# A change to a kernel

A Trainium2 kernel in raw Bass. Each change is traced through the code before it is run; then its result is given, and at the end why.

## The inputs

From the reference program:

~~~python
kernel_name = 'mk_seq_preln_d1_jaxref_r4_f01435'
_drawn_inputs = setup_inputs
def setup_inputs(seed: int=0):
    np.random.seed(seed)
    _w = jnp.asarray
    def _L0_attn_setup():
        import jax, jax.numpy as jnp
        import numpy as np
        BLOCK_H = 32
        BLOCK_W = 32
        N_FEAT = 1024
        K_FEAT = 1024
        key = jax.random.key(seed)
        k1, k2, k3 = jax.random.split(key, 3)
        data = jax.random.normal(k1, (4, 256, K_FEAT), dtype=jnp.float32)
        weight = jax.random.normal(k2, (N_FEAT, K_FEAT), dtype=jnp.float32) * 0.02
        nb, kb = (N_FEAT // BLOCK_H, K_FEAT // BLOCK_W)
        block_pattern = jax.random.randint(k3, (nb, kb), 0, 2, dtype=jnp.int32)
        mask = jnp.repeat(jnp.repeat(block_pattern, BLOCK_H, axis=0), BLOCK_W, axis=1)
        return {'data': data, 'weight': weight, 'mask': mask}
    _L0_attn_in = _L0_attn_setup()
    def _L0_ffn_setup():
        import jax, jax.numpy as jnp
        import numpy as np
        TOP_K = 2
        key = jax.random.key(seed)
        k0, k1, k2 = jax.random.split(key, 3)
        B, S, D, H, E = (4, 512, 1024, 1024, 8)
        sc = 1.0 / np.sqrt(D).astype(np.float32)
        x = jax.random.normal(k0, (B, S, D), dtype=jnp.float32)
        W_gate = jax.random.normal(k1, (D, E), dtype=jnp.float32) * sc
        b_gate = jnp.zeros((E,), dtype=jnp.float32)
        W_e = jax.random.normal(k2, (E, D, H), dtype=jnp.float32) * sc
        b_e = jnp.zeros((E, H), dtype=jnp.float32)
        return {'x': x, 'W_gate': W_gate, 'b_gate': b_gate, 'W_e': W_e, 'b_e': b_e}
    _L0_ffn_in = _L0_ffn_setup()
    _d = {'L0_attn_data': _L0_attn_in['data'], 'L0_attn_weight': _L0_attn_in['weight'], 'L0_attn_mask': _L0_attn_in['mask'], 'L0_ffn_W_gate': _L0_ffn_in['W_gate'], 'L0_ffn_b_gate': _L0_ffn_in['b_gate'], 'L0_ffn_W_e': _L0_ffn_in['W_e'], 'L0_ffn_b_e': _L0_ffn_in['b_e']}
    _x0 = _d['L0_attn_data']
    _d['L0_attn_data'] = jax.random.normal(jax.random.fold_in(jax.random.key(seed), 1), (4, 512, 1024), dtype=_x0.dtype)
    del _x0
    return _d
def setup_inputs(seed=0):
    import zlib
    import numpy as np
    out = dict(_drawn_inputs(seed))
    spreads = {'L0_ffn_b_gate': (0.0, 0.1), 'L0_ffn_b_e': (0.0, 0.1)}
    factors = {}
    for name, (base, spread) in spreads.items():
        noise = np.random.default_rng([zlib.crc32(name.encode()), seed]).standard_normal(out[name].shape)
        drawn = base * np.exp(spread * noise) if base else spread * noise
        out[name] = jnp.asarray(drawn.astype(out[name].dtype))
    for name, factor in factors.items():
        out[name] = (out[name] * factor).astype(out[name].dtype)
    return out
~~~

## The kernel

This version passes the check below. Parts that the changes do not touch are left out, as marked.

~~~python
from contextlib import ExitStack
import concourse.bass as bass
from concourse import mybir
F32 = mybir.dt.float32
F32R = mybir.dt.float32r
F16 = mybir.dt.float16
BF16 = mybir.dt.bfloat16
I32 = mybir.dt.int32
U16 = mybir.dt.uint16
ALU = mybir.AluOpType
ACT = mybir.ActivationFunctionType
AX = mybir.AxisListType
P = 128
EPS = 1e-5
TOP_K = 2
HI, LO = 0, 1
PASSES = [(HI, HI), (HI, LO), (LO, HI)]
# ... lines 18 to 21 left out
def build(nc, data, weight, w_gate, b_gate, w_e, b_e, data_t, weight_t, mask_blocks, out):
    N_TOK, D = data.shape
    N_EXP, _, H = w_e.shape
    KT = D // P
    NB = N_TOK // P
    HALF = 512
    NH = H // HALF
    NT = D // P
    SUB = 32
    NSUB = D // SUB
    JB = N_TOK // P
# ... lines 33 to 37 left out
    FIRST = 4
# ... lines 39 to 41 left out
    SURE = N_BLOCKS - 3
    FEW = 16
    assert (SNAP + 1) * P * TOP_K >= EARLY * P * N_EXP and SNAP < NB - 3
    assert TAIL < SURE and N_EXP % 2 == 0 and JB == 2 * N_EXP
    assert D == 1024 and H == D and weight.shape == (D, D) and NC == P and N_EXP == 8
    HD = D // 2
    N_QUART = 4
    QUARTER = D // N_QUART
# ... lines 50 to 55 stand in the diff
        x2_planes = nc.dram_tensor("x2_planes", (N_TOK, 2 * D), U16, kind="Internal").ap()
        cursor = [(nc.sbuf_base + 63) // 64 * 64]
        def at(name, shape, dt, offset):
            return nc.alloc_sbuf_tensor_at(name, shape, dt, offset=offset)
        def sb(name, shape, dt):
            size = 1
            for s in shape[1:]:
                size *= s
            size *= 2 if dt == F16 else 4
            t = at(name, shape, dt, cursor[0])
            cursor[0] += (size + 31) // 32 * 32
            return t
# ... lines 68 to 70 left out
        w_stage = at("w_stage", [P, NT, D], F32, slot_base)
# ... lines 72 to 74 left out
        wT = at("wT", [P, 2, KT, DG], F32R, slot_base + slot_bytes)
        cursor[0] += 2 * KT * GC * 4
        w3 = at("w3", [P, 3, KT, H], BF16, slot_base)
        raw_offset = cursor[0]
        raw = sb("raw", [P, 2, H], F32)
        bias_offset = cursor[0]
        planes = [at("planes_even", [P, 2, D], U16, raw_offset), at("planes_odd", [P, 2, D], U16, bias_offset + H * 4)]
        bias_slot = sb("bias_slot", [P, 2, H], F32)
        xb = sb("xb", [P, 2, D], F32)
        xr_offset = cursor[0]
        xr = sb("xr", [P, 2, D], F32)
# ... lines 86 to 92 stand in the diff
        tri = sb("tri", [P, P], F16)
        ones16 = sb("ones16", [P, P], F16)
# ... lines 95 to 105 left out
        diagonal = sb("diagonal", [P, NSUB], F32)
        fold = diagonal[:, 0:2 * N_EXP]
        off_group = sb("off_group", [P, P // SUB], F32)
        block_sum = sb("block_sum", [P, KT], F32)
        row_sum = sb("row_sum", [P, NT], F32)
# ... lines 111 to 119 stand in the diff
        foldedT = sb("foldedT", [P, QUARTER], F32)
        blocks_k = sb("blocks_k", [P, KT, NSUB], BF16)
        blocks_n = sb("blocks_n", [P, KT, P // SUB], F16)
# ... lines 123 to 131 left out
        cursor[0] = end
# ... lines 133 to 184 left out
        place = sb("place", [P, 1], F32)
# ... lines 186 to 188 left out
        end, cursor[0] = cursor[0], xr_offset
# ... lines 190 to 232 left out
        def rows_of(b, cols=slice(0, D)):
            return (rows_a[:, cols], rows_b[:, cols], x2[:, 0, cols], x2[:, 1, cols])[ring_of(b)]
        def resid(t, cols=slice(0, D)):
            if t < FIRST:
                return w_stage[:, 2 + t, cols]
            return (xr[:, 0, cols], x2T[:].rearrange("p k t -> p (k t)")[:, cols], xr[:, 1, cols])[t % 3]
# ... lines 239 to 249 stand in the diff
            return ctx.enter_context(nc.psum_tensor(name, shape, dt))
        psT = ps("psT", [P, 2, KT, P])
        psOG = ps("psOG", [P, NH + 1, HALF])
        psO = psOG[:, 0:NH, :]
        psG = psOG[:, NH, :]
        psS = ps("psS", [P, HALF])
        psN = psS[:, 0:2 * N_EXP].rearrange("p (a e) -> p a e", e=N_EXP)
        psF = psS[:, 0:QUARTER]
        psU = psG[:, 256:512]
        def psB(c):
            at_col = 256 + NSUB * (c // 2)
            return (psG, psS)[c % 2][:, at_col:at_col + NSUB]
# ... lines 262 to 265 left out
        def acc(t, n):
            if t >= FIRST and n == 1:
                return sides
            if t in (1, 2):
                return psT[:, t - 1, n * KT // 2:(n + 1) * KT // 2, :].rearrange("p k t -> p (k t)")
            return psO[:, n, :]
# ... lines 272 to 278 left out
        psL4 = psT[:, 1, KT // 2, 0:2 * N_EXP * FIRST].rearrange("p (t a) -> p t a", t=FIRST)
        psQ = psT[:, 1, 0, :]
        def sem(name):
            return ctx.enter_context(nc.semaphore(name))
        def even_odd(name):
            return [sem(name + "_even"), sem(name + "_odd")]
        s_first, s_const, s_vconst = sem("s_first"), sem("s_const"), sem("s_vconst")
        s_wg, s_bg = sem("s_wg"), sem("s_bg")
        s_spare = sem("s_spare")
        s_w = [sem(f"s_w{r}") for r in range(NT)]
# ... lines 289 to 294 stand in the diff
        l_xr, l_x1 = ([sem(f"{n}_{i}") for i in range(3)] for n in ("l_xr", "l_x1"))
        l_w0 = [sem(f"l_w0_{kt}") for kt in range(KT)]
        l_x2, l_add = (even_odd(n) for n in ("l_x2", "l_add"))
        l_gather = [sem(f"l_gather{i}") for i in range(3)]
        l_planes_in = even_odd("l_planes_in")
        c_sum, c_blocks, c_blocks_n, c_wlo = sem("c_sum"), sem("c_blocks"), sem("c_blocks_n"), sem("c_wlo")
        c_spread, c_spread_n, c_repeat = sem("c_spread"), sem("c_spread_n"), sem("c_repeat")
        c_masked, c_whi, c_rows = sem("c_masked"), sem("c_whi"), sem("c_rows")
# ... lines 303 to 308 stand in the diff
        c_prep, c_part, c_fold, c_gw = sem("c_prep"), sem("c_part"), sem("c_fold"), sem("c_gw")
        c_fold_out, c_unfold = sem("c_fold_out"), sem("c_unfold")
        c_gate, c_gated, c_logit = sem("c_gate"), sem("c_gated"), sem("c_logit")
        c_gate_hi, c_gate_lo, c_open, c_zero = sem("c_gate_hi"), sem("c_gate_lo"), sem("c_open"), sem("c_zero")
        c_top, c_pos, c_hot, c_ids, c_queue = sem("c_top"), sem("c_pos"), sem("c_hot"), sem("c_ids"), sem("c_queue")
        c_tab_d, c_tab_p = sem("c_tab_d"), sem("c_tab_p")
        c_hi0, c_lo0, c_split = sem("c_hi0"), sem("c_lo0"), sem("c_split")
        c_turn, c_rhi, c_rlo, c_half = sem("c_turn"), sem("c_rhi"), sem("c_rlo"), sem("c_half")
        c_out, c_seed, c_bits = sem("c_out"), sem("c_seed"), sem("c_bits")
        c_first, c_pick = sem("c_first"), sem("c_pick")
        c_pace = sem("c_pace")
        l_tail = [sem(f"l_tail{i}") for i in range(N_BLOCKS - SURE)]
        c_w3, c_x3 = sem("c_w3"), sem("c_x3")
# ... lines 322 to 349 left out
        def landed(b):
# ... lines 351 to 362 left out
        assert [b for b in range(TAIL) if by_dma(b)] == list(range(5, 5 + 2 * N_TURNS, 2))
# ... lines 364 to 367 left out
        def x_side(t):
            return psT[:, 0, :, :] if t == NB else raw_t(t).rearrange("p (k t) -> p k t", t=P)
# ... lines 370 to 374 left out
        PAIR = NT // NH
# ... lines 376 to 383 stand in the diff
                elif t >= 8:
                    eng.wait_ge(c_xlo, t - 1)
                landed = l_x0[t] if t < FIRST + 2 else l_x[t % 2]
                eng.dma_start(raw_t(t), data_t[t]).then_inc(landed, 16)
            def load_rows(t):
                if t < FIRST:
                    eng.wait_ge(c_wlo, 3 + t)
# ... lines 391 to 393 left out
                landed = l_xr0[t] if t < FIRST else l_xr[t % 3]
                eng.dma_start(resid(t), data[t * P:(t + 1) * P, :]).then_inc(landed, 16)
            def load_mask(c):
                eng.dma_start(mask_stage[:, c, :], mask_blocks[c * P:(c + 1) * P, :]).then_inc(s_m[c], 16)
            def load_wt(c):
                eng.dma_start(w_stage[:, c, :], weight_t[c * P:(c + 1) * P, :]).then_inc(s_w[c], 16)
            def load_w(r):
                eng.wait_ge(c_sum, r + 1)
                eng.dma_start(row_stage[:, r, :], weight[r * P:(r + 1) * P, :]).then_inc(s_r[r], 16)
# ... lines 403 to 410 left out
                eng.dma_start(x2_rows[t * P:(t + 1) * P, :], x2[:, t % 2, :]).then_inc(l_x2[t % 2], 16)
# ... lines 412 to 430 stand in the diff
            load_rows(3)
            load_x(4)
            eng.dma_start(bg[:], b_gate.partition_broadcast(P)).then_inc(s_bg, 16)
            load_rows(4)
            load_x(5)
# ... lines 436 to 449 left out
            def expert_of(place):
                return eng.value_load(expert_at[0:1, place:place + 1], min_val=0, max_val=N_EXP - 1)
# ... lines 452 to 457 stand in the diff
                if FIRST + 3 <= i + 1 < NB:
# ... lines 459 to 503 left out
        def _(eng):
            def one_pass(i, psum, p, moving, seeded=False):
                a, b = PASSES[i]
                for kt in range(KT):
                    last = eng.matmul(psum, xT[:, p, a, kt, :], moving(b, kt), start=(i == 0 and kt == 0 and not seeded),
                                      stop=(i == len(PASSES) - 1 and kt == KT - 1), skip_group_check=seeded)
                return last
            def products(psum, p, moving, seeded=False):
                for i in range(len(PASSES)):
                    last = one_pass(i, psum, p, moving, seeded)
                return last
            def w_half(n):
                return lambda part, kt: wT[:, part, kt, n * HALF:(n + 1) * HALF]
            def spread_k(c):
                eng.wait_ge(c_blocks, c + 1)
# ... lines 519 to 530 stand in the diff
                last.then_inc(c_spread_n, 1)
# ... lines 532 to 547 stand in the diff
                chunk(1, c, t)
            def sides_pass(i, p):
                part_x, part_w = PASSES[i]
                for kt in range(KT):
                    done = i == len(PASSES) - 1 and kt == KT - 1
                    eng.matmul(psO[:, 1, 0:SIDE], xT[:, p, part_x, kt, :], wT[:, part_w, kt, HALF:HALF + SIDE],
                               start=False, stop=done, skip_group_check=True)
                    last = eng.matmul(psR, xT[:, p, part_x, kt, :], wT[:, part_w, kt, HALF + SIDE:DG],
# ... lines 556 to 560 left out
            def project_pass(t, n, i):
                if n == 0 and i == 0:
                    eng.wait_ge(c_xhi, t + 1)
                if n == 0 and i == 2:
                    eng.wait_ge(c_xlo, t + 1)
                if i == 0 and t == FIRST - 1:
                    eng.wait_ge(c_res, n + 1)
                if i == 0 and t >= FIRST:
                    eng.wait_ge(c_sown, NH * (t - FIRST) + n + 1)
                if i == 0 and t >= FIRST and n == 1:
                    eng.wait_ge(c_gate_lo, 1)
                if t >= FIRST and n == 1:
                    last = sides_pass(i, t % 2)
                else:
                    last = one_pass(i, acc(t, n), t % 2, w_half(n), t >= FIRST)
                if i == len(PASSES) - 1:
                    last.then_inc(c_mm, 1)
# ... lines 578 to 580 left out
            def enqueue(t):
# ... lines 582 to 584 left out
                for e in range(N_EXP):
                    last = eng.matmul(psQ[:, e * JB:(e + 1) * JB], row_hot[:, e, :], blk_tok[:, e, :],
# ... lines 587 to 591 left out
            def fold_w(r):
                if r == 0:
                    eng.wait_ge(s_wg, 16)
                eng.wait_ge(c_rows, r + 1)
                for q in range(N_QUART):
                    last = eng.matmul(psF[32 * q:32 * q + N_EXP, :], wg[:, r, :], row_stage[:, r, q * QUARTER:(q + 1) * QUARTER],
                                      start=(r == 0), stop=(r == NT - 1))
                if r == NT - 1:
                    last.then_inc(c_fold, 1)
            def row_of_sums(n):
                eng.wait_ge(c_diag, PAIR * (n + 1))
                eng.wait_ge(c_res, NH + n + 1)
                eng.matmul(psT[:, 0, PAIR * n:PAIR * (n + 1), :].rearrange("p r n -> p (r n)"), ones[:],
                           diagonals[:, PAIR * n:PAIR * (n + 1), :].rearrange("p r n -> p (r n)"),
                           start=True, stop=True).then_inc(c_sums, 1)
# ... lines 607 to 684 stand in the diff
                eng.matmul(psN4[:, 0, :], tri[:], chosen_all, start=True, stop=False, skip_group_check=True)
# ... lines 686 to 688 left out
                for s in range(FIRST):
                    last = eng.matmul(psN4[:, 1, 0:N_EXP], ones16[:], chosen4[:, s, :], start=(s == 0), stop=(s == FIRST - 1),
                                      skip_group_check=True)
                last.then_inc(c_pos, 1)
            def positions(t):
                g = group_of(t)
                eng.wait_ge(c_top, TOP * (g - 1) + 10)
# ... lines 696 to 742 stand in the diff
            project_pass(5, 0, 0)
            project_pass(5, 0, 1)
            positions_first()
            project_pass(5, 0, 2)
            project_pass(5, 1, 0)
            enqueue(0)
            project_pass(5, 1, 1)
# ... lines 750 to 770 left out
            def transpose_rows(b):
# ... lines 772 to 780 left out
                for kt in range(KT):
                    place = psT[:, turn_bank(b), kt, :]
                    rows = rows_of(b, slice(kt * P, (kt + 1) * P))
# ... lines 784 to 834 left out
            for b in range(EARLY, SURE):
# ... lines 836 to 841 left out
                for n in range(NH):
                    cols = slice(n * HALF, (n + 1) * HALF)
                    eng.wait_ge(c_seed, NH * b + n + 1)
                    moving = lambda part, kt: slots[:, bass.ds(s, 1), part, kt, cols].rearrange("p a n -> p (a n)")
                    for i in range(len(PASSES)):
                        if n == 0 and i == len(PASSES) - 1:
                            eng.wait_ge(c_rlo, b)
                        last = one_pass(i, psO[:, n, :], b % 2, moving, True)
# ... lines 850 to 852 left out
            def column_pass(i, n, b):
                piece_x, piece_w = TERMS[i]
                width = eng.shape_register(0)
                for kt in range(KT):
                    last = eng.matmul(result(b, n).shape_from_register(width), x3[b - SURE][:, piece_x, kt, :],
# ... lines 858 to 863 left out
            for b in range(SURE, N_BLOCKS):
                eng.move_shape([eng.shape_register(0)], [[(1, columns[b - SURE])]])
                for n in range(NH):
                    eng.wait_ge(c_seed, NH * b + n + 1)
                    for i in range(len(TERMS)):
                        if n == 0 and i in X3_READY:
                            eng.wait_ge(c_x3, X3 * (b - SURE) + X3_READY[i])
                        last = column_pass(i, n, b)
                    last.then_inc(c_half, 1)
        @block.scalar
        def _(eng):
            def x_hi(t):
                if t == NB:
                    eng.wait_ge(c_t1, 1)
                elif t < FIRST + 2:
                    eng.wait_ge(l_x0[t], 16)
                else:
                    eng.wait_ge(l_x[t % 2], 16 * ((t - FIRST) // 2))
# ... lines 882 to 887 stand in the diff
                    eng.wait_ge(c_sum, c)
                eng.activation(rows_a[:], mask_stage[:, c, :], ACT.Copy, accum_out=block_sum[:, c:c + 1]).then_inc(c_sum, 1)
                eng.wait_ge(c_sum, c + 1)
# ... lines 891 to 899 stand in the diff
                else:
# ... lines 901 to 907 left out
                eng.activation(junk(t), resid(t), ACT.Copy, scale=-1.0 / D, accum_out=minus_mean1[:, t:t + 1]).then_inc(c_mean1, 1)
# ... lines 909 to 917 left out
            def sum_diagonal(r):
                eng.wait_ge(c_rows, r + 1)
                eng.activation(diagonals[:, r, :], ident[:], ACT.Copy, scale=row_sum[:, r:r + 1]).then_inc(c_diag, 1)
# ... lines 921 to 923 left out
            def fold_out():
                eng.wait_ge(c_fold, 1)
                eng.activation(foldedT[:], psF, ACT.Copy).then_inc(c_fold_out, 1)
            def seed_mean(t, n):
                if n == 0:
                    eng.wait_ge(c_srow, 1)
                    eng.wait_ge(c_mean1, t + 1)
                eng.wait_ge(c_res, NH * (t - 1) + n + 1)
                if n == 1:
                    eng.wait_ge(c_zero, t - FIRST + 1)
                own_row = sum_row[:, n * HALF:(n + 1) * HALF]
                eng.activation(acc(t, n), two_sides(own_row) if n == 1 else own_row, ACT.Copy,
                               scale=minus_mean1[:, t:t + 1]).then_inc(c_sown, 1)
# ... lines 937 to 957 stand in the diff
                eng.wait_ge(c_rs2, RS2 * (t + 1))
                eng.activation(x2[:, t % 2, :], resid(t), ACT.Identity,
                               bias=shift2[:, t:t + 1], scale=inverse2[:, t:t + 1]).then_inc(c_ln2, 1)
            eng.wait_ge(c_prep, 1)
# ... lines 962 to 977 stand in the diff
            w_hi(5)
            block_sums(7)
            w_hi(6)
# ... lines 981 to 993 stand in the diff
            square1(2)
            sum_diagonal(5)
            mean1(3)
            square1(3)
# ... lines 998 to 1020 stand in the diff
            square1(6)
# ... lines 1022 to 1024 left out
            x_hi(6)
            split_planes(3)
            seed_mean(5, 1)
# ... lines 1028 to 1044 left out
            def seed_half(b, slot, n):
                cols = slice(n * HALF, (n + 1) * HALF)
# ... lines 1047 to 1181 left out
        def _(eng):
# ... lines 1183 to 1195 left out
            def stats2_half(t, n):
# ... lines 1197 to 1202 left out
                eng.bn_stats(st[:, n, :], resid(t, slice(n * HD, (n + 1) * HD))).then_inc(c_st2, 1)
            def stats2(t):
                if t >= 2:
# ... lines 1206 to 1211 stand in the diff
                                  ALU.subtract).then_inc(c_xlo, 1)
            def residual(t, n):
                cols = slice(n * HALF, (n + 1) * HALF)
                if n == 0:
                    eng.wait_ge(c_rs1, RS1 * (t + 1))
                eng.wait_ge(c_mm, NH * t + n + 1)
                rows = two_sides(resid(t, cols)) if t >= FIRST and n == 1 else resid(t, cols)
                eng.scalar_tensor_tensor(rows, acc(t, n), kept[:, t:t + 1], rows, ALU.mult, ALU.add).then_inc(c_res, 1)
            def correct(t, n):
                cols = slice(n * HALF, (n + 1) * HALF)
                if n == 0:
                    eng.wait_ge(c_srow, 1)
                    eng.wait_ge(c_shift, t + 1)
                eng.wait_ge(c_res, NH * t + n + 1)
                eng.scalar_tensor_tensor(resid(t, cols), sum_row[:, cols], shift1[:, t:t + 1], resid(t, cols),
                                         ALU.mult, ALU.add).then_inc(c_cor, 1)
# ... lines 1228 to 1418 left out
            def early_tokens():
                eng.wait_ge(c_ids, SNAP + 1)
                eng.tensor_tensor(first_queue[:], psQ.rearrange("p (e j) -> p j e", j=JB)[:, 0:EARLY, :],
                                  first[:].unsqueeze(1).to_broadcast([P, EARLY, N_EXP]), ALU.mult).then_inc(c_pick, 1)
# ... lines 1423 to 1426 left out
            def split_chunk(e, kt):
# ... lines 1428 to 1430 left out
                eng.tensor_copy(slots[:, e % 2, HI, kt, :], raw[:, kt % 2, :]).then_inc(c_split, 1)
                eng.wait_ge(c_split, c + 1)
# ... lines 1433 to 1444 stand in the diff
                eng.tensor_tensor(blocks_n[:], block_sum[:].unsqueeze(2).to_broadcast([P, KT, P // SUB]),
                                  off_group[:].unsqueeze(1).to_broadcast([P, KT, P // SUB]), ALU.is_gt).then_inc(c_blocks_n, 1)
            def gate_columns():
                eng.wait_ge(s_wg, 16)
                eng.tensor_reduce(wg_part[:], wg[:].rearrange("p k e -> p e k"), AX.X, ALU.add).then_inc(c_part, 1)
                eng.tensor_copy(gates[:, :, 0:N_EXP], wg[:]).then_inc(c_gw, 1)
            def fold_parts():
                eng.wait_ge(c_unfold, 1)
                folded = psU.rearrange("p (c q x) -> p q c x", q=N_QUART, x=32)[:, :, :, 0:N_EXP]
                eng.tensor_copy(gates[:, :, N_EXP:2 * N_EXP].rearrange("p (q c) e -> p q c e", q=N_QUART), folded).then_inc(c_gw, 1)
                eng.wait_ge(c_gw, 3)
                eng.tensor_reduce(fold_part[:], gates[:, :, N_EXP:2 * N_EXP].rearrange("p k e -> p e k"), AX.X, ALU.add).then_inc(c_part, 1)
            def fold_centre():
                eng.wait_ge(c_unfold, 2)
                eng.tensor_copy(wg_sum[:], psW).then_inc(c_gw, 1)
                eng.wait_ge(c_part, 2)
                eng.scalar_tensor_tensor(gates[:, :, N_EXP:2 * N_EXP], psV.unsqueeze(1).to_broadcast([P, KT, N_EXP]), -1.0 / D,
                                         gates[:, :, N_EXP:2 * N_EXP], ALU.mult, ALU.add).then_inc(c_gw, 1)
            def gate_lo():
                eng.wait_ge(c_gate_hi, 1)
                eng.tensor_tensor(wT[:, LO, :, D:DG], gates[:, :, 0:GC], wT[:, HI, :, D:DG].bitcast(F32), ALU.subtract).then_inc(c_gate_lo, 1)
            def open_zero():
# ... lines 1467 to 1473 stand in the diff
                eng.wait_ge(s_r[r], 16)
                rows = row_stage[:, r, :].rearrange("p (g s) -> p g s", s=SUB)
                keep = psD[:, r * NSUB:(r + 1) * NSUB].unsqueeze(2).to_broadcast([P, NSUB, SUB])
# ... lines 1477 to 1537 stand in the diff
            stats2_half(2, 0)
# ... lines 1539 to 1543 left out
            residual(4, 0)
# ... lines 1545 to 1717 left out
        def _(eng):
# ... lines 1719 to 1777 left out
            def gather_rows(b):
                if by_dma(b):
# ... lines 1780 to 1785 left out
                    else:
                        eng.wait_ge(*landed(b - 2))
# ... lines 1788 to 1795 left out
                known = (SNAP + 1) * P if b < EARLY else N_TOK
# ... lines 1797 to 1802 stand in the diff
            inverse_std1(4)
# ... lines 1804 to 1880 left out
def kernel(**inputs):
# ... lines 1882 to 1885 left out
    B, S, D = inputs["L0_attn_data"].shape
# ... lines 1887 to 1906 left out
~~~

## The check

Each version is built for the chip and then run in the instruction-level simulator with its race detector on. The run must end, and the outputs must be finite and agree with the reference within bounds. A version can fail by a data race, a semaphore race, a deadlock, NaN or inf, wrong values, a read of memory that it has not written, or a refusal by the build. The simulator fills memory that was never written with NaN and refuses most reads of bytes that still belong to an earlier tile. The race detector takes semaphore waits and drains, with what follows from them, as order. Queue order serves between TensorE's matmuls and transposes, except in the row-tile case below; on another engine it does not order a compute instruction's write after an earlier compute instruction's read, whatever the distance. It also counts as data races, when nothing orders them, two engines on one PSUM bank and 32-partition quadrant, reads included; two matmuls from different row tiles of one tiling mode into one bank and quadrant; and two Pool instructions in which different Q7 cores both read or both write the same 16 partitions, the cores being counted from each operand's start partition. A wait on an engine's compute instruction covers its earlier compute instructions. Most reads of SBUF or PSUM bytes last written under another tensor's name are refused, padding included.

## Change 1, to the kernel above

~~~diff
--- before.py
+++ after.py
@@ -50,6 +50,8 @@
     GC = 2 * N_EXP
     DG = D + GC
     SIDE = HALF // 2
+    TRIO = 3
+    SEEN = 2
     ctx = ExitStack()
     with ctx:
         x2_rows = nc.dram_tensor("x2_rows", (N_TOK, D), F32, kind="Internal").ap()
@@ -86,7 +88,9 @@
         x3 = [at("x3_0", [P, 3, KT, P], BF16, slot_base + 6 * KT * H), at("x3_1", [P, 3, KT, P], BF16, slot_base + 6 * KT * H + 6 * D),
               at("x3_2", [P, 3, KT, P], BF16, cursor[0])]
         xT = sb("xT", [P, 2, 2, KT, P], F32R)
+        x2_offset = cursor[0]
         x2 = sb("x2", [P, 2, D], F32)
+        xT_third = at("xT_third", [P, 2, KT, P], F32R, x2_offset)
         x2T = sb("x2T", [P, KT, P], F32)
         ident = sb("ident", [P, P], F32)
         group = sb("group", [P, P], BF16)
@@ -111,9 +115,9 @@
         routing_offset = cursor[0]
         row_hot = sb("row_hot", [P, N_EXP, P], F16)
         gates = sb("gates", [P, KT, 32], F32)
-        gated = sb("gated", [P, P], F32)
         ones = sb("ones", [P, P], F32)
-        assert cursor[0] == routing_offset + D * 4
+        assert cursor[0] <= routing_offset + D * 4
+        cursor[0] = routing_offset + D * 4
         rows_b_offset = cursor[0]
         rows_b = sb("rows_b", [P, D], F32)
         end, cursor[0] = cursor[0], rows_b_offset
@@ -239,11 +243,18 @@
         def uses_of(ring, t):
             return len([u for u in range(FIRST, t) if u % 3 == ring])
         def raw_t(t):
-            place = {2: 0, 3: 1, 4: 6, 5: 7}.get(t)
+            if t == 2:
+                return bias_slot[:, 0, :]
+            place = {3: 1, 4: 0, 5: 7}.get(t)
             return xb[:, t % 2, :] if place is None else w_stage[:, place, :]
+        def x_parts(t):
+            return xT_third[:] if t == 2 else xT[:, t % 2]
+        def steps(c, n):
+            return NH * c + n + 1 if c < SEEN else SEEN * (NH - 1) + c + 1
         spread = row_hot[:].rearrange("p e r -> p (e r)").rearrange("p (r q) -> p r q", q=P)
         sum_row = raw[:, 1, :]
         diagonals = bias_slot[:, 1, :].rearrange("p (r n) -> p r n", n=P)
+        gated = bias_slot[:, 1, 0:FIRST * P]
         def tok_col(b):
             return tok_early[:, b:b + 1] if b < EARLY else tok_of[:, b - EARLY:b - EARLY + 1]
         def ps(name, shape, dt=F32):
@@ -289,6 +300,7 @@
         s_m = [sem(f"s_m{r}") for r in range(NT)]
         l_x, l_raw, l_bias = (even_odd(n) for n in ("l_x", "l_raw", "l_bias"))
         l_x0 = [sem(f"l_x0_{t}") for t in range(FIRST + 2)]
+        l_x_first = [sem(f"l_x_first_{t}") for t in range(TRIO)]
         l_xr0 = [sem(f"l_xr0_{t}") for t in range(FIRST)]
         l_x1f = sem("l_x1f")
         s_r = [sem(f"s_r{r}") for r in range(NT)]
@@ -303,6 +315,7 @@
         c_diag, c_sums, c_srow = sem("c_diag"), sem("c_sums"), sem("c_srow")
         c_cor, c_sown, c_shift = sem("c_cor"), sem("c_sown"), sem("c_shift")
         c_top4, c_place = sem("c_top4"), sem("c_place")
+        c_xhi_first, c_xlo_first = ([sem(f"{n}_{t}") for t in range(TRIO)] for n in ("c_xhi_first", "c_xlo_first"))
         c_mean1, c_sq1, c_t1, c_xhi, c_xlo = sem("c_mean1"), sem("c_sq1"), sem("c_t1"), sem("c_xhi"), sem("c_xlo")
         c_mm, c_res, c_st2, c_ln2 = sem("c_mm"), sem("c_res"), sem("c_st2"), sem("c_ln2")
         c_rs1, c_rs2 = sem("c_rs1"), sem("c_rs2")
@@ -376,8 +389,8 @@
         @block.sync
         def _(eng):
             def load_x(t):
-                if t in (2, 3, 4, 5):
-                    eng.wait_ge(c_wlo, {2: 1, 3: 2, 4: 7, 5: 8}[t])
+                if t in (3, 4, 5):
+                    eng.wait_ge(c_wlo, {3: 2, 4: 1, 5: 8}[t])
                 elif t in (6, 7):
                     eng.wait_ge(c_xlo, t - 5)
                     eng.wait_ge(c_gate, t - 5)
@@ -412,19 +425,32 @@
             def store_planes(t):
                 eng.wait_ge(c_planes, t + 1)
                 eng.dma_start(x2_planes[t * P:(t + 1) * P, :], planes[t % 2][:].rearrange("p h d -> p (h d)")).then_inc(l_planes[t % 2], 16)
-            for c in range(KT):
+            def load_x_part(t, cols, landed):
+                eng.dma_start(raw_t(t)[:, cols], data_t[t, :, cols]).then_inc(landed, 16)
+            seen, rest = slice(0, SEEN * P), slice(SEEN * P, D)
+            load_mask(0)
+            load_wt(0)
+            load_x_part(0, seen, l_x_first[0])
+            load_mask(1)
+            for t in range(1, TRIO):
+                load_x_part(t, seen, l_x_first[t])
+            load_wt(1)
+            load_mask(2)
+            load_wt(2)
+            for t in range(TRIO):
+                load_x_part(t, rest, l_x0[t])
+            for c in range(SEEN + 1, KT):
                 load_mask(c)
                 load_wt(c)
-                if c < 2:
-                    load_x(c)
-            load_x(2)
+            load_w(0)
+            load_w(1)
+            load_w(2)
             load_rows(0)
-            load_w(0)
+            load_w(3)
+            load_w(4)
+            load_x(3)
             load_rows(1)
             eng.dma_start(wg[:], w_gate.rearrange("p (k e) -> p k e", e=N_EXP)).then_inc(s_wg, 16)
-            for r in range(1, 5):
-                load_w(r)
-            load_x(3)
             for r in range(5, NT):
                 load_w(r)
             load_rows(2)
@@ -452,6 +478,8 @@
             def w_rows(expert, kt):
                 return w_e[bass.ds(expert, 1), kt * P:(kt + 1) * P, :].rearrange("a p h -> (a p) h")
             def load_bias(place, expert):
+                if place == 0:
+                    eng.wait_ge(c_gate, TRIO)
                 eng.dma_start(bias_slot[:, place % 2, :],
                               b_e[bass.ds(expert, 1), :].rearrange("a h -> (a h)").partition_broadcast(P)).then_inc(l_bias[place % 2], 16)
             for i in range(FIRST, NB + 1):
@@ -519,12 +547,12 @@
                 if c == 1:
                     eng.wait_ge(s_vconst, NVCONST)
                 if c >= 2:
-                    eng.wait_ge(c_masked, c - 1)
+                    eng.wait_ge(c_masked, steps(c - 2, NH - 1))
                 eng.matmul(psB(c), group[:], blocks_k[:, c, :], start=True, stop=True).then_inc(c_spread, 1)
             def spread_n():
                 eng.wait_ge(c_repeat, 1)
                 eng.wait_ge(c_blocks_n, 1)
-                eng.wait_ge(c_masked, KT - 1)
+                eng.wait_ge(c_masked, steps(KT - 2, NH - 1))
                 for r in range(NT):
                     last = eng.matmul(psD[:, r * NSUB:(r + 1) * NSUB], spread[:, r, :], blocks_n[:].rearrange("p c g -> p (c g)"),
                                       start=True, stop=True)
@@ -532,16 +560,23 @@
             def chunk(i, c, t):
                 part_x, part_w = PASSES[i]
                 for n in range(NH):
-                    mm = eng.matmul(acc(t, n), xT[:, t, part_x, c, :], wT[:, part_w, c, n * HALF:(n + 1) * HALF],
+                    if i == 0:
+                        eng.wait_ge(c_whi, steps(c, n))
+                    mm = eng.matmul(acc(t, n), x_parts(t)[:, part_x, c, :], wT[:, part_w, c, n * HALF:(n + 1) * HALF],
                                     start=(i == 0 and c == 0), stop=(i == 1 and c == KT - 1))
                     if i == 1 and c == KT - 1:
                         mm.then_inc(c_mm, 1)
             def chunk_hh(c, t):
-                eng.wait_ge(c_whi, c + 1)
-                eng.wait_ge(c_xhi, t + 1)
+                if c < SEEN:
+                    eng.wait_ge(c_xhi_first[t], 1)
+                else:
+                    eng.wait_ge(c_xhi, t + 1)
                 chunk(0, c, t)
             def chunk_lh(c, t):
-                eng.wait_ge(c_xlo, t + 1)
+                if c < SEEN:
+                    eng.wait_ge(c_xlo_first[t], 1)
+                else:
+                    eng.wait_ge(c_xlo, t + 1)
                 chunk(2, c, t)
             def chunk_hl(c, t):
                 eng.wait_ge(c_wlo, c + 1)
@@ -607,78 +642,100 @@
             def gate(t):
                 if t == 0:
                     eng.wait_ge(c_gw, GATES)
-                else:
-                    eng.wait_ge(c_gated, t)
                 for kt in range(KT):
                     q = kt % N_QUART
-                    last = eng.matmul(psS[32 * q:32 * q + 32, 0:P], gates[:, kt, :], raw_t(t)[:, kt * P:(kt + 1) * P],
+                    last = eng.matmul(psS[32 * q:32 * q + 32, t * P:(t + 1) * P], gates[:, kt, :], raw_t(t)[:, kt * P:(kt + 1) * P],
                                       start=(kt < N_QUART), stop=(kt >= KT - N_QUART))
                 last.then_inc(c_gate, 1)
             def logits(t):
-                eng.wait_ge(c_gated, t + 1)
                 if t == 0:
+                    eng.wait_ge(c_gated, 1)
                     eng.wait_ge(c_res, 3 * NH)
-                eng.matmul(psL4[:, t, :], gated[:], fold, start=True, stop=True).then_inc(c_logit, 1)
+                eng.matmul(psL4[:, t, :], gated[:, t * P:(t + 1) * P], fold, start=True, stop=True).then_inc(c_logit, 1)
             eng.wait_ge(s_first, NFIRST)
             warm(WARM[0])
             spread_k(0)
             warm(WARM[1])
             chunk_hh(0, 0)
             chunk_lh(0, 0)
+            chunk_hh(0, 1)
+            chunk_hl(0, 0)
             spread_k(1)
-            chunk_hl(0, 0)
-            chunk_hh(0, 1)
             chunk_hl(0, 1)
             chunk_lh(0, 1)
+            chunk_hh(0, 2)
+            chunk_hl(0, 2)
+            chunk_lh(0, 2)
             chunk_hh(1, 0)
             chunk_hh(1, 1)
+            chunk_hh(1, 2)
+            spread_k(2)
+            chunk_lh(1, 0)
             chunk_lh(1, 1)
-            spread_k(2)
+            chunk_lh(1, 2)
+            chunk_hl(1, 0)
             chunk_hl(1, 1)
-            chunk_hl(1, 0)
-            chunk_lh(1, 0)
-            spread_k(3)
+            chunk_hl(1, 2)
             chunk_hh(2, 0)
             chunk_hh(2, 1)
+            chunk_hl(2, 0)
+            spread_k(3)
+            chunk_hl(2, 1)
+            chunk_lh(2, 0)
             chunk_lh(2, 1)
-            chunk_lh(2, 0)
-            chunk_hl(2, 0)
+            chunk_hh(2, 2)
+            chunk_hl(2, 2)
+            chunk_lh(2, 2)
+            chunk_hh(3, 0)
+            chunk_hh(3, 1)
+            chunk_lh(3, 0)
             spread_k(4)
-            chunk_hh(3, 0)
-            chunk_lh(3, 0)
-            chunk_hh(3, 1)
-            chunk_hl(2, 1)
-            spread_k(5)
             chunk_lh(3, 1)
             chunk_hl(3, 0)
             chunk_hl(3, 1)
+            chunk_hh(3, 2)
+            chunk_lh(3, 2)
+            chunk_hl(3, 2)
+            chunk_hh(4, 0)
+            spread_k(5)
             chunk_hh(4, 1)
-            chunk_hh(4, 0)
+            chunk_lh(4, 0)
             chunk_lh(4, 1)
-            chunk_lh(4, 0)
             chunk_hl(4, 0)
+            chunk_hl(4, 1)
+            chunk_hh(4, 2)
+            chunk_lh(4, 2)
+            chunk_hl(4, 2)
             chunk_hh(5, 0)
-            chunk_hl(4, 1)
             spread_k(6)
             chunk_hh(5, 1)
+            chunk_lh(5, 0)
+            chunk_lh(5, 1)
             chunk_hl(5, 0)
-            chunk_lh(5, 0)
+            chunk_hl(5, 1)
+            chunk_hh(6, 0)
             spread_k(7)
-            chunk_hl(5, 1)
-            chunk_lh(5, 1)
             chunk_hh(6, 1)
+            chunk_lh(6, 0)
             chunk_lh(6, 1)
-            chunk_hh(6, 0)
-            chunk_lh(6, 0)
             chunk_hl(6, 0)
+            chunk_hl(6, 1)
             spread_n()
-            chunk_hl(6, 1)
+            chunk_hh(5, 2)
+            chunk_lh(5, 2)
+            chunk_hl(5, 2)
             chunk_hh(7, 0)
             chunk_lh(7, 0)
             chunk_hl(7, 0)
             chunk_hh(7, 1)
             chunk_lh(7, 1)
             chunk_hl(7, 1)
+            chunk_hh(6, 2)
+            chunk_lh(6, 2)
+            chunk_hl(6, 2)
+            chunk_hh(7, 2)
+            chunk_lh(7, 2)
+            chunk_hl(7, 2)
             def positions_first():
                 eng.wait_ge(c_top4, 12)
                 chosen_all = chosen4[:].rearrange("p t e -> p (t e)")
@@ -696,47 +753,33 @@
                 eng.wait_ge(c_place, PLACE * (g - 1) + 2)
                 eng.matmul(psN[:, 0, :], tri[:], chosen[:], start=True, stop=True)
                 eng.matmul(psN[:, 1, :], ones16[:], chosen[:], start=True, stop=True).then_inc(c_pos, 1)
-            project_pass(2, 0, 0)
-            project_pass(2, 0, 1)
-            fold_w(0)
-            fold_w(1)
-            project_pass(2, 0, 2)
-            project_pass(2, 1, 0)
-            fold_w(2)
-            fold_w(3)
-            project_pass(2, 1, 1)
-            row_of_sums(0)
-            project_pass(2, 1, 2)
-            fold_w(4)
-            fold_w(5)
             project_pass(3, 0, 0)
-            row_of_sums(1)
             project_pass(3, 0, 1)
-            fold_w(6)
-            fold_w(7)
+            for r in range(NT // 2):
+                fold_w(r)
             project_pass(3, 0, 2)
+            for r in range(NT // 2, NT):
+                fold_w(r)
+            for n in range(NH):
+                row_of_sums(n)
+            project_pass(3, 1, 0)
             eng.wait_ge(c_fold_out, 1)
             for c in range(QUARTER // P):
                 last = eng.transpose(psU[:, c * P:(c + 1) * P], foldedT[:, c * P:(c + 1) * P], ident[:])
             last.then_inc(c_unfold, 1)
-            project_pass(3, 1, 0)
+            project_pass(3, 1, 1)
             eng.wait_ge(c_part, 2)
             eng.matmul(psW, ones[:], wg_part[:], start=True, stop=True)
             eng.matmul(psV, ones[:], fold_part[:], start=True, stop=True).then_inc(c_unfold, 1)
-            project_pass(3, 1, 1)
-            gate(0)
+            project_pass(3, 1, 2)
             open_side()
-            project_pass(3, 1, 2)
-            logits(0)
-            gate(1)
+            for t in range(FIRST):
+                gate(t)
             project_pass(4, 0, 0)
-            logits(1)
-            gate(2)
+            for t in range(FIRST):
+                logits(t)
             project_pass(4, 0, 1)
             project_pass(4, 0, 2)
-            gate(3)
-            logits(2)
-            logits(3)
             project_pass(4, 1, 0)
             project_pass(4, 1, 1)
             project_pass(4, 1, 2)
@@ -882,6 +925,12 @@
                 if t >= 2:
                     eng.wait_ge(c_mm, NH * (t - 1))
                 eng.activation(xT[:, t % 2, HI, :, :], x_side(t), ACT.Copy).then_inc(c_xhi, 1)
+            def x_hi_first(t):
+                eng.wait_ge(l_x_first[t], 16)
+                eng.activation(x_parts(t)[:, HI, 0:SEEN, :], x_side(t)[:, 0:SEEN, :], ACT.Copy).then_inc(c_xhi_first[t], 1)
+            def x_hi_rest(t):
+                eng.wait_ge(l_x0[t], 16)
+                eng.activation(x_parts(t)[:, HI, SEEN:, :], x_side(t)[:, SEEN:, :], ACT.Copy).then_inc(c_xhi, 1)
             def block_sums(c):
                 eng.wait_ge(s_m[c], 16)
                 if c > 0:
@@ -891,9 +940,10 @@
                 if c == 0:
                     eng.wait_ge(c_prep, 1)
                 eng.activation(blocks_k[:, c, :], diagonal[:], ACT.Copy, scale=block_sum[:, c:c + 1]).then_inc(c_blocks, 1)
-            def w_hi(c):
-                eng.wait_ge(c_masked, c + 1)
-                eng.activation(wT[:, HI, c, 0:D], w_stage[:, c, :], ACT.Copy).then_inc(c_whi, 1)
+            def w_hi(c, n=None):
+                cols = slice(0, D) if n is None else slice(n * HALF, (n + 1) * HALF)
+                eng.wait_ge(c_masked, steps(c, NH - 1 if n is None else n))
+                eng.activation(wT[:, HI, c, cols], w_stage[:, c, cols], ACT.Copy).then_inc(c_whi, 1)
             def mean1(t):
                 if t < FIRST:
                     eng.wait_ge(l_xr0[t], 16)
@@ -937,21 +987,22 @@
             def gate_hi():
                 eng.wait_ge(c_gw, GATES)
                 eng.activation(wT[:, HI, :, D:DG], gates[:, :, 0:GC], ACT.Copy).then_inc(c_gate_hi, 1)
-            def gate_out(t):
-                eng.wait_ge(c_gate, t + 1)
-                if t > 0:
-                    eng.wait_ge(c_logit, t)
-                eng.activation(gated[:], psS[:, 0:P], ACT.Copy).then_inc(c_gated, 1)
+            def gates_out():
+                eng.wait_ge(c_gate, FIRST)
+                eng.activation(gated, psS[:], ACT.Copy).then_inc(c_gated, 1)
             def split_planes(t):
                 eng.wait_ge(c_ln2, t + 1)
                 if t == 0:
                     eng.wait_ge(s_spare, 16)
                 elif t == 1:
                     eng.wait_ge(c_sums, NH)
+                    eng.wait_ge(c_logit, FIRST)
                 else:
                     eng.wait_ge(l_planes[t % 2], 16 * (t // 2))
                 eng.activation(planes[t % 2][:], x2[:, t % 2, :].bitcast(U16).rearrange("p (d h) -> p h d", h=2), ACT.Copy).then_inc(c_planes, 1)
             def norm2(t):
+                if t == 0:
+                    eng.wait_ge(c_mm, NH * TRIO)
                 if t >= 2:
                     eng.wait_ge(l_x2[t % 2], 16 * (t // 2))
                     eng.wait_ge(c_planes, t - 1)
@@ -962,16 +1013,20 @@
             eng.activation(spread.rearrange("p r (g s) -> p (r g) s", s=SUB),
                            diagonal[:].unsqueeze(2).to_broadcast([P, NSUB, SUB]), ACT.Copy).then_inc(c_repeat, 1)
             block_sums(0)
-            x_hi(0)
-            w_hi(0)
+            w_hi(0, 0)
+            x_hi_first(0)
+            w_hi(0, 1)
             block_sums(1)
-            x_hi(1)
-            w_hi(1)
+            w_hi(1, 0)
+            w_hi(1, 1)
             block_sums(2)
+            x_hi_rest(0)
+            x_hi_rest(1)
+            w_hi(2)
             block_sums(3)
-            w_hi(2)
+            x_hi_rest(2)
+            w_hi(3)
             block_sums(4)
-            w_hi(3)
             block_sums(5)
             w_hi(4)
             block_sums(6)
@@ -981,13 +1036,12 @@
             w_hi(7)
             mean1(0)
             square1(0)
-            x_hi(2)
+            sum_diagonal(0)
+            sum_diagonal(1)
+            sum_diagonal(2)
             mean1(1)
             square1(1)
-            sum_diagonal(0)
-            sum_diagonal(1)
             x_hi(3)
-            sum_diagonal(2)
             sum_diagonal(3)
             sum_diagonal(4)
             mean1(2)
@@ -998,23 +1052,20 @@
             sum_diagonal(6)
             sum_diagonal(7)
             x_hi(4)
+            fold_out()
             copy_sums()
             mean1(4)
-            fold_out()
             square1(4)
+            seed_mean(4, 0)
             mean1(5)
             square1(5)
+            gate_hi()
             norm2(0)
             split_planes(0)
-            gate_hi()
-            gate_out(0)
-            seed_mean(4, 0)
-            gate_out(1)
+            gates_out()
+            seed_mean(4, 1)
             x_hi(5)
-            seed_mean(4, 1)
-            gate_out(2)
             norm2(1)
-            gate_out(3)
             mean1(6)
             split_planes(1)
             seed_mean(5, 0)
@@ -1206,6 +1257,15 @@
                     eng.wait_ge(c_rs2, RS2 * (t - 1))
                 eng.wait_ge(c_st2, ST * t + 2)
                 eng.bn_aggr(mv[:, t % 2, :], st[:].rearrange("p g s -> p (g s)")).then_inc(c_st2, 1)
+            def x_lo_part(t, part, landed):
+                eng.tensor_tensor(x_parts(t)[:, LO, part, :], x_side(t)[:, part, :], x_parts(t)[:, HI, part, :].bitcast(F32),
+                                  ALU.subtract).then_inc(landed, 1)
+            def x_lo_first(t):
+                eng.wait_ge(c_xhi_first[t], 1)
+                x_lo_part(t, slice(0, SEEN), c_xlo_first[t])
+            def x_lo_rest(t):
+                eng.wait_ge(c_xhi, t + 1)
+                x_lo_part(t, slice(SEEN, KT), c_xlo)
             def x_lo(t):
                 eng.wait_ge(c_xhi, t + 1)
                 eng.tensor_tensor(xT[:, t % 2, LO, :, :], x_side(t), xT[:, t % 2, HI, :, :].bitcast(F32),
@@ -1433,12 +1493,14 @@
                 eng.tensor_tensor(slots[:, e % 2, LO, kt, :], raw[:, kt % 2, :],
                                   slots[:, e % 2, HI, kt, :].bitcast(F32), ALU.subtract).then_inc(c_split, 1)
             FAR = 3.0e38
-            def mask_w(c):
+            def mask_w(c, n=None):
+                parts, part = (1, 0) if n is None else (NH, n)
+                groups = NSUB // parts
                 eng.wait_ge(c_spread, c + 1)
                 eng.wait_ge(s_w[c], 16)
-                rows = w_stage[:, c, :].rearrange("p (g s) -> p g s", s=SUB)
-                eng.scalar_tensor_tensor(rows, psB(c).unsqueeze(2).to_broadcast([P, NSUB, SUB]), 0.0, rows,
-                                         ALU.is_gt, ALU.mult).then_inc(c_masked, 1)
+                rows = w_stage[:, c, part * groups * SUB:(part + 1) * groups * SUB].rearrange("p (g s) -> p g s", s=SUB)
+                keep = psB(c)[:, part * groups:(part + 1) * groups].unsqueeze(2).to_broadcast([P, groups, SUB])
+                eng.scalar_tensor_tensor(rows, keep, 0.0, rows, ALU.is_gt, ALU.mult).then_inc(c_masked, 1)
             def sums_by_rows():
                 eng.wait_ge(c_prep, 2)
                 eng.wait_ge(c_sum, KT)
@@ -1467,7 +1529,7 @@
                 eng.wait_ge(c_open, 1)
                 eng.memset(psL, 0.0).then_inc(c_zero, 1)
             def w_lo(c):
-                eng.wait_ge(c_whi, c + 1)
+                eng.wait_ge(c_whi, steps(c, NH - 1))
                 eng.tensor_tensor(wT[:, LO, c, 0:D], w_stage[:, c, :], wT[:, HI, c, 0:D].bitcast(F32), ALU.subtract).then_inc(c_wlo, 1)
             def mask_rows(r):
                 eng.wait_ge(c_spread_n, 1)
@@ -1477,61 +1539,66 @@
                 eng.scalar_tensor_tensor(rows, rows, 1.0, keep, ALU.mult, ALU.mult, accum_out=row_sum[:, r:r + 1]).then_inc(c_rows, 1)
             eng.wait_ge(s_first, NFIRST)
             eng.tensor_scalar(off_group[:], group[:].rearrange("p (g s) -> p g s", s=SUB)[:, :, 0], -FAR, FAR, ALU.mult, ALU.add).then_inc(c_prep, 1)
-            mask_w(0)
-            x_lo(0)
+            mask_w(0, 0)
+            mask_w(0, 1)
+            x_lo_first(0)
             w_lo(0)
-            mask_w(1)
-            x_lo(1)
+            x_lo_first(1)
+            mask_w(1, 0)
+            mask_w(1, 1)
+            x_lo_first(2)
             w_lo(1)
             mask_w(2)
+            x_lo_rest(0)
+            w_lo(2)
+            x_lo_rest(1)
             mask_w(3)
-            w_lo(2)
+            x_lo_rest(2)
+            w_lo(3)
             mask_w(4)
-            w_lo(3)
+            w_lo(4)
             mask_w(5)
-            w_lo(4)
             w_lo(5)
             mask_w(6)
+            w_lo(6)
             sums_by_rows()
             mask_w(7)
-            w_lo(6)
             w_lo(7)
             mask_rows(0)
             mask_rows(1)
             gate_columns()
-            x_lo(2)
+            mask_rows(2)
+            mask_rows(3)
             residual(0, 0)
             residual(0, 1)
-            mask_rows(2)
+            mask_rows(4)
+            x_lo(3)
             residual(1, 0)
             residual(1, 1)
-            mask_rows(3)
-            mask_rows(4)
-            x_lo(3)
             mask_rows(5)
             mask_rows(6)
             mask_rows(7)
             residual(2, 0)
             residual(2, 1)
+            residual(3, 0)
             x_lo(4)
             correct(0, 0)
+            fold_parts()
             correct(0, 1)
             stats2_half(0, 0)
             stats2_half(0, 1)
             stats2(0)
+            fold_centre()
+            gate_lo()
             correct(1, 0)
             correct(1, 1)
-            fold_parts()
-            residual(3, 0)
-            correct(2, 0)
-            fold_centre()
-            correct(2, 1)
+            residual(3, 1)
             stats2_half(1, 0)
             stats2_half(1, 1)
             stats2(1)
-            residual(3, 1)
-            gate_lo()
+            correct(2, 0)
             open_zero()
+            correct(2, 1)
             correct(3, 0)
             correct(3, 1)
             x_lo(5)
@@ -1797,6 +1864,11 @@
                 eng.indirect_dma_start(rows_of(b), None, x2_rows[0:known, :],
                                        bass.IndirectOffsetOnAxis(ap=tok_col(b), axis=0),
                                        bounds_check=known - 1, oob_is_err=False).then_inc(l_gather[turns_of_pe(b) % 3], 16)
+            def x_hi_first(t):
+                eng.wait_ge(l_x_first[t], 16)
+                eng.tensor_copy(x_parts(t)[:, HI, 0:SEEN, :], x_side(t)[:, 0:SEEN, :]).then_inc(c_xhi_first[t], 1)
+            for t in range(1, TRIO):
+                x_hi_first(t)
             for t in range(FIRST):
                 inverse_std1(t)
             inverse_std2(0)
~~~

### Trace

1. Hunks in order.
   - Constants `TRIO = 3`, `SEEN = 2`.
   - `xT_third` placed over `x2`.
   - `gated` leaves the routing area and becomes `bias_slot[:, 1, 0:512]`.
   - `raw_t(2)` becomes `bias_slot[:, 0]`; `raw_t(4)` becomes `w_stage[:, 0]`.
   - `steps` numbers `c_masked` and `c_whi`. New semaphores are `l_x_first`, `c_xhi_first`, `c_xlo_first`.
   - The sync queue loads x in two column parts. `load_bias(0)` gains `c_gate` 3.
   - TensorE runs blocks 0, 1, 2 chunk by chunk, regroups `fold_w`, and puts four `gate` outputs side by side in `psS`.
   - ScalarE gains `x_hi_first`, `x_hi_rest` and `gates_out`. VectorE gains half masks and split `x_lo`. Pool makes the first x parts for blocks 1 and 2.

2. Space. `row_hot` 2048 + `gates` 1024 + `ones` 512 = 3584 bytes, and the cursor is then set to offset + 4096, as before. `xT_third` is 2·8·128·4 = 8192 bytes, equal to `x2` (2·1024·4). `gated` is 512 floats of a 1024-float row. Nothing grows.

3. Counts from `steps`. c=0 gives 1, 2; c=1 gives 3, 4; c=2 gives 2+3 = 5; c=7 gives 10. VectorE issues `mask_w(0,0), (0,1), (1,0), (1,1)`, then 2..7, ten increments; ScalarE issues `w_hi` in the same pattern. `spread_k(2)` waits 2, `spread_k(7)` waits steps(5,1)=8, `spread_n` waits 9, which is after `mask_w(6)`. These equal the old meaning.

4. Half masks. Part n covers 16 groups of 32, columns 512n to 512n+511. `w_hi(0,0)` reads only the half released by count 1 while VectorE writes the other. `chunk` waits `steps(c, n)` before each hh half; every lh(c,·) follows hh(c,0), which waited for both halves of `wT` HI. Every hl(c,t) follows hh(c,t) and waits `c_wlo`.

5. First x parts. Chunks 0 and 1 wait `c_xhi_first[t]` or `c_xlo_first[t]`; later chunks wait `c_xhi`/`c_xlo` t+1. `x_hi_rest` 0, 1, 2 then `x_hi(3)` give `c_xhi` 1..4, and `c_xlo` runs likewise. The DMA parts are columns 0:256 and 256:1024, disjoint and with separate semaphores. The Pool copy is SBUF to SBUF over 128 partitions, legal for that engine, and each core stays on its own partitions.

6. Does the interleaving deadlock?
   - Start: scalar `w_hi(0,0)`, `x_hi_first(0)`, `w_hi(0,1)`, `block_sums(1)` need only masks 1 and 2. TensorE reaches `spread_k(1)` after hl(0,0), whose `w_lo(0)` precedes `mask_w(1,0)` on VectorE. lh(0,2) needs `x_lo_first(2)`, behind `mask_w(1,·)`, and `spread_k(1)` is already issued.
   - Middle: lh(2,2) needs `x_lo_rest(2)`, behind `mask_w(3)`, behind `spread_k(3)`, which TensorE issued earlier. hh(4,0) needs `mask_w(4)`, released by `spread_k(4)`, also earlier.
   - End: hh(7,0) needs `mask_w(7)`, which needs `spread_k(7)` and `sums_by_rows` with `c_sum` 8; all are upstream.

7. PSUM for block 2: `acc(2,n)` is the two banks of `psT[:, 1]`, `acc(1,n)` the two of `psT[:, 0]`, `acc(0,n)` `psO`. Each group has its own bank, and hh(0,t) carries the only start. `c_mm` rises 2, 4, 6 at hl(7,0), hl(7,1), hl(7,2), the last chunk of each block, matching `residual`'s waits.

8. Can `norm2(0)` overwrite `xT_third` early? It waits `eng.wait_ge(c_mm, NH * TRIO)`, 6, so every block 2 matmul is finished, and through those the Pool, scalar and vector accesses. `norm2(1)` follows on the same engine with that wait behind it. `x2` is then rewritten under its own name.

9. xT reuse. `x_hi(3)` waits `c_mm` 4 for block 1's half; `x_hi(4)` waits 6, past block 0. Both cover the readers.

10. `gate`. Output columns are 128t to 128t+127 of one bank, column tile 32q. gate(1)'s start clears bits over the bank in quadrant q. The Trainium skill's PSUM page says only bits clear, not data; gate(0) has finished accumulating in that quadrant by then, so its data remains. M = 32 fills every partition, so the full `psS[:]` read in `gates_out` sees written data. It waits `c_gate` 4.

11. `gated` over `diagonals`. `gates_out` writes after `c_gate` 4, later on TensorE than both `row_of_sums`. `split_planes(1)` takes the bytes as `planes_odd` only after `c_logit` 4. Logits wait `c_gated` 1 and `c_res` 6, freeing the `psL4` bank.

12. `raw_t(2)` is read last by `gate(2)`; `load_bias(0)` waits `c_gate` 3. Could `raw_t(4)` in `w_stage[:, 0]` be lost sooner than in slot 6? Its last reader, `x_lo(4)`, precedes `fold_parts` and `fold_centre` on VectorE, hence precedes `c_gw` GATES and every `c_gate` increment. Any guard that protected old `raw_t(2)` there through its gate covers it; the slot's later writes are left out. `load_x(4)` itself waits `c_wlo` 1, after all users of weight chunk 0.

13. Regrouped tail. project(3,0,0) needs `c_res` 1 and `x_hi(3)`, which sits behind `sum_diagonal(2)` and needs `c_rows` 3; `mask_rows(2)` precedes `residual(0,0)`. `row_of_sums(1)` needs `c_diag` 8 and `c_res` 4. Scalar `fold_out` now precedes `copy_sums`, and both releases come from TensorE before project(3,1,0). `fold_parts` needs `c_unfold` 1, after `correct(0,0)`, which needs `copy_sums`. No cycle appears. `seed_mean(4,1)` needs `open_zero`, whose `residual(3,1)` needs `c_mm` 8, all before project(4,1,0).

14. `open_side()` used to follow `gate(0)` and its `c_gw` wait; now it comes first. If `psV` or `psW` shares the bank it writes, and it has no wait of its own, `fold_centre`'s read would be unordered. Its body and those definitions are left out, as is the place of `junk(t)`, so neither supports a finding.

15. Weighing: no printed line yields a fault. The riskiest new access is `xT_third` over `x2`, closed by the `c_mm` 6 wait in `norm2(0)`. The remaining doubt is step 14's moved `open_side()`, a possible bank race. The forecast is that the version passes.

Verdict before the run: it passes the check (chance of passing: 75 in 100).

### Result

The version passed the check. It also gave the right result on a Trainium2 chip.

## Why change 1 passed

A near version failed with a semaphore race:

~~~text
SemaphoreRace: Activation (I-12546) waits for semaphore $128 l_x0_0 >= 16, which can be met by SP (I-205) (incremented it to 16) and also by SP (I-212) (incremented it to 32): on hardware the wait may pass after either.
~~~

From that version to this one:

~~~diff
--- before.py
+++ after.py
@@ -301,4 +301,5 @@
         l_x, l_raw, l_bias = (even_odd(n) for n in ("l_x", "l_raw", "l_bias"))
         l_x0 = [sem(f"l_x0_{t}") for t in range(FIRST + 2)]
+        l_x_first = [sem(f"l_x_first_{t}") for t in range(TRIO)]
         l_xr0 = [sem(f"l_xr0_{t}") for t in range(FIRST)]
         l_x1f = sem("l_x1f")
@@ -425,18 +426,18 @@
                 eng.wait_ge(c_planes, t + 1)
                 eng.dma_start(x2_planes[t * P:(t + 1) * P, :], planes[t % 2][:].rearrange("p h d -> p (h d)")).then_inc(l_planes[t % 2], 16)
-            def load_x_part(t, cols):
-                eng.dma_start(raw_t(t)[:, cols], data_t[t, :, cols]).then_inc(l_x0[t], 16)
+            def load_x_part(t, cols, landed):
+                eng.dma_start(raw_t(t)[:, cols], data_t[t, :, cols]).then_inc(landed, 16)
             seen, rest = slice(0, SEEN * P), slice(SEEN * P, D)
             load_mask(0)
             load_wt(0)
-            load_x_part(0, seen)
+            load_x_part(0, seen, l_x_first[0])
             load_mask(1)
             for t in range(1, TRIO):
-                load_x_part(t, seen)
+                load_x_part(t, seen, l_x_first[t])
             load_wt(1)
             load_mask(2)
             load_wt(2)
             for t in range(TRIO):
-                load_x_part(t, rest)
+                load_x_part(t, rest, l_x0[t])
             for c in range(SEEN + 1, KT):
                 load_mask(c)
@@ -926,8 +927,8 @@
                 eng.activation(xT[:, t % 2, HI, :, :], x_side(t), ACT.Copy).then_inc(c_xhi, 1)
             def x_hi_first(t):
-                eng.wait_ge(l_x0[t], 16)
+                eng.wait_ge(l_x_first[t], 16)
                 eng.activation(x_parts(t)[:, HI, 0:SEEN, :], x_side(t)[:, 0:SEEN, :], ACT.Copy).then_inc(c_xhi_first[t], 1)
             def x_hi_rest(t):
-                eng.wait_ge(l_x0[t], 32)
+                eng.wait_ge(l_x0[t], 16)
                 eng.activation(x_parts(t)[:, HI, SEEN:, :], x_side(t)[:, SEEN:, :], ACT.Copy).then_inc(c_xhi, 1)
             def block_sums(c):
@@ -1865,5 +1866,5 @@
                                        bounds_check=known - 1, oob_is_err=False).then_inc(l_gather[turns_of_pe(b) % 3], 16)
             def x_hi_first(t):
-                eng.wait_ge(l_x0[t], 16)
+                eng.wait_ge(l_x_first[t], 16)
                 eng.tensor_copy(x_parts(t)[:, HI, 0:SEEN, :], x_side(t)[:, 0:SEEN, :]).then_inc(c_xhi_first[t], 1)
             for t in range(1, TRIO):
~~~

`load_x_part` brings each of blocks 0, 1 and 2 in as two DMAs, and the engine that makes the first HI part must know that columns `seen` have landed. The passing version gives that part its own semaphore: `load_x_part(0, seen, l_x_first[0])`, then `eng.wait_ge(l_x_first[t], 16)`. The `rest` part alone raises `l_x0[t]`, so each wait for 16 has exactly one DMA behind it.

In the near version both parts did `.then_inc(l_x0[t], 16)`, and `x_hi_first` waited `l_x0[t]` at 16. The message says that Activation's wait on `l_x0_0 >= 16` can be met by SP I-205 (to 16) and by SP I-212 (to 32). Those are the `seen` and `rest` loads of block 0: only these two raise `l_x0[0]`, and the printed queue puts `rest` seven DMAs after `seen`, as 212 is to 205. The wait at 16 is the one in Activation's `x_hi_first(0)`.

The deciding rule is behind the message: for two DMAs on one semaphore, an increment that a wait did not count must be ordered after the wait or after the increments that it counted. The printed sync queue waits for nothing between the two loads, so `rest` was ordered after neither. The Trainium skill's DMA page gives the chip's reason: a DMA's 16 is made up of the increments of engines that finish independently, so two DMAs in flight on one semaphore can reach 16 before the first has fully landed. Stale `seen` columns in the near version on a chip: not run.

The trace in hindsight. The forecast was right. Step 5 holds the deciding fact, "disjoint and with separate semaphores", though without saying what a shared one would do; step 15 ranked the `x2` overlay as riskiest instead.

Step 6 is false in "need only masks 1 and 2": `x_hi_first(0)` also waits `l_x_first[0]` at 16 and `block_sums(1)` waits `s_m[1]` at 16. Both are DMA loads that the sync queue issues before its first wait, so no cycle follows.

Step 12 rested on unseen lines for later writes into `w_stage[:, 0]`, and step 14 on the body of `open_side` and the places of `psV`, `psW` and `junk(t)`. The pass shows that the checker found no fault in any of them.

To carry over. When one load is split into two DMAs and a consumer waits for the first part only, check that each part has its own semaphore, or that the other part's increments are ordered after that wait or after the first part's increments.
